# A change to a kernel

A Trainium2 kernel in raw Bass. Each change is traced through the code before it is run; then its result is given, and at the end why.

## The inputs

From the reference program:

~~~python
kernel_name = 'mk_prb_d1_jaxref_r8_2b400a'
_drawn_inputs = setup_inputs
def setup_inputs(seed: int=0):
    np.random.seed(seed)
    _w = jnp.asarray
    def _L0_attn_setup():
        import jax, jax.numpy as jnp
        import numpy as np
        B, S, D, H, F = (4, 1024, 128, 16, 64)
        DK = D // H
        EPS = 1e-06
        def _heads(x, W, b):
            y = jnp.einsum('bsd,de->bse', x, W) + b
            return y.reshape(x.shape[0], x.shape[1], H, DK).transpose(0, 2, 1, 3)
        key = jax.random.key(seed)
        ks = jax.random.split(key, 6)
        scale = 1.0 / np.sqrt(D)
        x = jax.random.normal(ks[0], (B, S, D), dtype=jnp.float32)
        Wq = jax.random.normal(ks[1], (D, D), dtype=jnp.float32) * scale
        Wk = jax.random.normal(ks[2], (D, D), dtype=jnp.float32) * scale
        Wv = jax.random.normal(ks[3], (D, D), dtype=jnp.float32) * scale
        Wo = jax.random.normal(ks[4], (D, D), dtype=jnp.float32) * scale
        rw = jax.random.normal(ks[5], (H, DK, F), dtype=jnp.float32) / np.sqrt(DK)
        zb = jnp.zeros((D,), dtype=jnp.float32)
        return {'x': x, 'Wq': Wq, 'bq': zb, 'Wk': Wk, 'bk': zb, 'Wv': Wv, 'bv': zb, 'Wo': Wo, 'bo': zb, 'rw': rw}
    _L0_attn_in = _L0_attn_setup()
    def _L0_ffn_setup():
        import jax, jax.numpy as jnp
        import numpy as np
        E, H, I = (8, 128, 512)
        B, S = (4, 256)
        key = jax.random.key(seed)
        k0, k1, k2, k3 = jax.random.split(key, 4)
        s = 0.02
        return {'hidden_states': jax.random.normal(k0, (B, S, H), dtype=jnp.float32), 'w1': jax.random.normal(k1, (E, H, I), dtype=jnp.float32) * s, 'b1': jnp.zeros((E, I), dtype=jnp.float32), 'w2': jax.random.normal(k2, (E, I, H), dtype=jnp.float32) * s, 'b2': jnp.zeros((E, H), dtype=jnp.float32), 'wr': jax.random.normal(k3, (H, E), dtype=jnp.float32) * s, 'br': jnp.zeros((E,), dtype=jnp.float32)}
    _L0_ffn_in = _L0_ffn_setup()
    _d = {'L0_attn_x': _L0_attn_in['x'], 'L0_attn_Wq': _L0_attn_in['Wq'], 'L0_attn_bq': _L0_attn_in['bq'], 'L0_attn_Wk': _L0_attn_in['Wk'], 'L0_attn_bk': _L0_attn_in['bk'], 'L0_attn_Wv': _L0_attn_in['Wv'], 'L0_attn_bv': _L0_attn_in['bv'], 'L0_attn_Wo': _L0_attn_in['Wo'], 'L0_attn_bo': _L0_attn_in['bo'], 'L0_attn_rw': _L0_attn_in['rw'], 'L0_ffn_w1': _L0_ffn_in['w1'], 'L0_ffn_b1': _L0_ffn_in['b1'], 'L0_ffn_w2': _L0_ffn_in['w2'], 'L0_ffn_b2': _L0_ffn_in['b2'], 'L0_ffn_wr': _L0_ffn_in['wr'], 'L0_ffn_br': _L0_ffn_in['br']}
    _x0 = _d['L0_attn_x']
    _d['L0_attn_x'] = jax.random.normal(jax.random.fold_in(jax.random.key(seed), 1), (16, 256, 128), dtype=_x0.dtype)
    del _x0
    return _d
def setup_inputs(seed=0):
    import zlib
    import numpy as np
    out = dict(_drawn_inputs(seed))
    spreads = {'L0_attn_bq': (0.0, 0.8),
     'L0_attn_bk': (0.0, 0.8),
     'L0_attn_bv': (0.0, 0.1),
     'L0_attn_bo': (0.0, 0.1),
     'L0_ffn_b1': (0.0, 0.636),
     'L0_ffn_b2': (0.0, 0.1),
     'L0_ffn_br': (0.0, 0.1)}
    factors = {}
    for name, (base, spread) in spreads.items():
        noise = np.random.default_rng([zlib.crc32(name.encode()), seed]).standard_normal(out[name].shape)
        drawn = base * np.exp(spread * noise) if base else spread * noise
        out[name] = jnp.asarray(drawn.astype(out[name].dtype))
    for name, factor in factors.items():
        out[name] = (out[name] * factor).astype(out[name].dtype)
    return out
~~~

## The kernel

This version passes the check below. Parts that the changes do not touch are left out, as marked.

~~~python
from contextlib import ExitStack
import concourse.bass as bass
from concourse import mybir
F32 = mybir.dt.float32
F32R = mybir.dt.float32r
BF16 = mybir.dt.bfloat16
I32 = mybir.dt.int32
ALU = mybir.AluOpType
ACT = mybir.ActivationFunctionType
AX = mybir.AxisListType
P = 128
D = 128
NBATCH, S = 16, 256
K = S // P
TILES = NBATCH * K
ROWS = NBATCH * S
H, DK, F = 16, 8, 64
G = 4
GH = H // G
GD = GH * DK
NC = H * F // P
HD = D // NC
E, I = 8, 512
IB = I // P
SLOTS = TILES + E - 1
XW = D + 2
CB = 2
CT = CB * K
CN = CB * S
CHUNKS = NBATCH // CB
VW = D + E
RT = 8
MERGED = 11
LATE = NBATCH - MERGED
AHEAD = 8
SLOT_RING = 10
Y_RING = 8
W1_RING = 4
X_RING = 4
H_RING = 4
HID = 3
REGS = 3
EARLY = 4
EARLY_X = {1: range(K * MERGED, K * MERGED + 3), 2: range(K * MERGED + 3, K * MERGED + 6), 3: range(K * MERGED + 6, TILES)}
NORM = [2] + [3] * (CHUNKS - 1)
COMP2 = D * E // P
BP = (2 * D + E) // E
CW = COMP2 + E
RW = 2 * XW
WX = I + IB
LN_EPS = 1e-5
EPS = 1e-6
def build(nc, x, Wq, bq, Wk, bk, Wv, bv, Wo, bo, rw, w1, b1, w2, b2, wr, br, out):
    ctx = ExitStack()
    with ctx:
        def sb(name, shape, dt):
            return ctx.enter_context(nc.sbuf_tensor(name, shape, dt))
        def sem(name):
            return ctx.enter_context(nc.semaphore(name))
        def strided(ap, dims):
            return bass.AP(ap.tensor, ap.offset, [list(ap.ap[0])] + [list(d) for d in dims])
        sorted_r = nc.dram_tensor("sorted_r", [SLOTS * P, RW], F32, kind="Internal").ap()
        w1x = nc.dram_tensor("w1x", [E * P, WX], F32, kind="Internal").ap()
        halves = sorted_r.rearrange("q (h w) -> (q h) w", h=2)
        ident = sb("ident", [P, P], F32)
        before = sb("before", [P, P], BF16)
# ... lines 67 to 80 left out
        ln_eps = sb("ln_eps", [P, 1], F32)
# ... lines 82 to 94 left out
        v_all = sb("v_all", [P, TILES, VW], F32)
# ... lines 96 to 110 left out
        warm = sb("warm", [P, 1], F32)
# ... lines 112 to 119 left out
        earlier = sb("earlier", [P, E, TILES], BF16)
# ... lines 121 to 124 left out
        first_slot = sb("first_slot", [P, E], F32)
        place_a = sb("place_a", [P, E, TILES], F32)
        place_b = sb("place_b", [P, E, TILES], F32)
        place_f = sb("place_f", [P, TILES], F32)
        place_i = sb("place_i", [P, TILES], I32)
        place_x = sb("place_x", [P, TILES], I32)
        place_r = sb("place_r", [P, TILES], I32)
        slot_no_i = sb("slot_no_i", [P, SLOTS], I32)
        slot_no = sb("slot_no", [P, SLOTS], F32)
        passed = sb("passed", [P, SLOTS, E], F32)
        expert_f = sb("expert_f", [P, SLOTS], F32)
        expert_no = sb("expert_no", [P, SLOTS], I32)
        gate_d = sb("gate_d", [P, TILES], F32)
        gate_e = sb("gate_e", [P, TILES], F32)
        gate_s = sb("gate_s", [P, TILES], F32)
        slot_rows = [sb(f"slot_rows{u}", [P, RW], F32) for u in range(SLOT_RING)]
        w1_slot = [sb(f"w1_slot{u}", [P, WX], F32) for u in range(W1_RING)]
        xsT = [sb(f"xsT{u}", [P, P], F32) for u in range(X_RING)]
        hidden_T = [q_all[:, u * I:(u + 1) * I] for u in range(H_RING)]
        y_sb = [k_all[:, u * D:(u + 1) * D] for u in range(Y_RING)]
        feat = [ctx.enter_context(nc.psum_tensor(f"feat{n}", [P, 1024], F32)) for n in range(2)]
        kv_ps_t = ctx.enter_context(nc.psum_tensor("kv_bank", [P, 512], F32))
        kt_ps_t = ctx.enter_context(nc.psum_tensor("kt_bank", [P, 512], F32))
        o_ps_t = ctx.enter_context(nc.psum_tensor("o_bank", [P, 512], F32))
        w_ps_t = ctx.enter_context(nc.psum_tensor("w_bank", [P, 512], F32))
        xnT_bank = [kv_ps_t[:, :], kt_ps_t[:, :]]
        q_bank = [feat[n][:, 0:CN] for n in range(2)]
        k_bank = [feat[n][:, CN:2 * CN] for n in range(2)]
        v_bank = [t[:, 0:K * VW].rearrange("p (k n) -> p k n", k=K) for t in (o_ps_t, w_ps_t)]
        rank_bank = w_ps_t[:, 0:E * TILES].rearrange("p (e t) -> p e t", e=E)
        count_bank = w_ps_t[:, E * TILES:E * TILES + E]
        kv_bank = kv_ps_t[:, 0:2 * (P + 1)].rearrange("p (a n) -> p a n", a=2)
        o_bank, kt_bank, wo_bank = o_ps_t[:, :], kt_ps_t[:, :], w_ps_t[:, 0:K * D]
        b1_bank = w_ps_t[:, 512 - E * IB:512]
        hid_bank = [feat[0][:, 0:I], feat[0][:, I:2 * I], feat[1][:, 0:I]]
        xsT_bank = [kv_ps_t[:, 0:P], feat[1][:, I:I + P]]
        y_bank = [o_ps_t[:, 0:D], kt_ps_t[:, 0:D]]
        zeroed = sem("zeroed")
        ones_made = sem("ones_made")
        eps_ready = sem("eps_ready")
        consts_ready = sem("consts_ready")
        rank_ready = sem("rank_ready")
        mask_ready = sem("mask_ready")
# ... lines 168 to 178 left out
        v_ps, v_saved = sem("v_ps"), sem("v_saved")
        v_spread = sem("v_spread")
        route, spread = sem("route"), sem("spread")
        counted, gate_in, gate_exp, placed = sem("counted"), sem("gate_in"), sem("gate_exp"), sem("placed")
        x_moved, r_moved = sem("x_moved"), sem("r_moved")
        kf_ps, qf_ps, kv_ps, turn_ps = sem("kf_ps"), sem("qf_ps"), sem("kv_ps"), sem("turn_ps")
        o_ps, pkT_ps, wo_ps = sem("o_ps"), sem("pkT_ps"), sem("wo_ps")
        k_act, k_dve, q_act, q_dve = sem("k_act"), sem("k_dve"), sem("q_act"), sem("q_dve")
        kv_ready, bias_ready, ka_ready, pk_ready = sem("kv_ready"), sem("bias_ready"), sem("ka_ready"), sem("pk_ready")
        inv_ready, tok_ready = sem("inv_ready"), sem("tok_ready")
        r_ready = sem("r_ready")
        slot_in = [sem(f"slot_in{u}") for u in range(SLOT_RING)]
        r_in = [sem(f"r_in{u}") for u in range(AHEAD)]
        w1_in = [sem(f"w1_in{u}") for u in range(W1_RING)]
        xsT_ps, xsT_ready = sem("xsT_ps"), sem("xsT_ready")
        hid_ps, hid_ready = sem("hid_ps"), sem("hid_ready")
        y_ps, y_gated, y_ready = sem("y_ps"), sem("y_gated"), sem("y_ready")
        y_out = [sem(f"y_out{u}") for u in range(Y_RING)]
        x_b = x.rearrange("b (p k) d -> b p (k d)", k=K)
        out_rows = out.rearrange("b s d -> (b s) d")
        def due(eng, s, n):
            if n > 0:
                eng.wait_ge(s, n)
        block = ctx.enter_context(nc.Block())
        @block.sync
        def _(sp):
            def load_x(c):
                sp.dma_start(x_all[:, CB * c:CB * (c + 1), :],
                             x_b[CB * c:CB * (c + 1)].rearrange("b p n -> p b n")).then_inc(x_in[c], 16)
            load_x(0)
# ... lines 209 to 226 left out
            sp.dma_start(sorted_r.rearrange("(j p) w -> p j w", p=P),
                         strided(ones_f[:, :], [(0, SLOTS), (1, RW)])).then_inc(filled, 16)
            sp.dma_start(w1x[:, 0:I], w1.rearrange("e p n -> (e p) n")).then_inc(w1x_in, 16)
            sp.dma_start(w2_sb[:, :].rearrange("p (e a d) -> p e a d", e=E, a=IB),
                         w2.rearrange("e (a p) d -> p e a d", p=P)).then_inc(w2_in, 16)
            sp.wait_ge(zeroed, 4)
# ... lines 233 to 237 left out
            sp.dma_start(w1x[:, I:WX].rearrange("(e p) a -> p e a", p=P),
                         b1_T[:, :].rearrange("p (e a) -> p e a", a=IB)).then_inc(w1x_in, 16)
            w1_reg = [sp.alloc_register(f"w1_of{n}") for n in range(2)]
            def load_w1(j):
                sp.reg_load(w1_reg[j % 2], expert_no[0:1, j:j + 1])
                e = sp.snap(w1_reg[j % 2], min_val=0, max_val=E - 1)
                due(sp, hid_ps, j - W1_RING + 1)
                due(sp, hid_ready, IB * (j - W1_RING + 1))
                sp.dma_start(w1_slot[j % W1_RING][:, :], w1x[bass.ds(e * P, P), :]).then_inc(w1_in[j % W1_RING], 16)
            def load_x_part(j):
                sp.dma_start(slot_rows[j][:, 0:XW], sorted_r[j * P:(j + 1) * P, 0:XW]).then_inc(slot_in[j], 16)
            def load_r_part(j):
                sp.dma_start(slot_rows[j][:, XW:RW], sorted_r[j * P:(j + 1) * P, XW:RW]).then_inc(r_in[j], 16)
            def load_slot(j):
                u = j % SLOT_RING
                due(sp, y_out[(j - SLOT_RING) % Y_RING], 16 * ((j - SLOT_RING) // Y_RING + 1))
                sp.dma_start(slot_rows[u][:, :], sorted_r[j * P:(j + 1) * P, :]).then_inc(slot_in[u], 16)
            sp.wait_ge(w1x_in, 32)
            sp.wait_ge(placed, 3)
            for j in range(W1_RING):
                load_w1(j)
            sp.wait_ge(x_moved, 16 * TILES)
            for j in range(AHEAD):
                load_x_part(j)
            sp.wait_ge(r_moved, 16 * LATE * K)
            for j in range(AHEAD):
                load_r_part(j)
                if j < 4:
                    load_w1(j + W1_RING)
            for j in range(AHEAD, SLOTS):
                load_w1(j)
                if j == AHEAD:
                    load_slot(j)
                    load_slot(j + 1)
                if j + 2 < SLOTS:
                    load_slot(j + 2)
        @block.gpsimd
        def _(pool):
            steps = [0]
            def then(ins):
                steps[0] += 1
                ins.then_inc(pool_step, 1)
                pool.wait_ge(pool_step, steps[0])
            pool.memset(ln_eps[:, :], LN_EPS).then_inc(eps_ready, 1)
            then(pool.memset(ident[:, :], 0.0))
            pool.affine_select(out=ident[:, :], in_=ident[:, :], compare_op=ALU.not_equal, fill=1.0, base=0,
                               pattern=[[-1, P]], channel_multiplier=1).then_inc(consts_ready, 1)
            pool.memset(ones_b[:, :], 1.0).then_inc(consts_ready, 1)
            def split_rows(c):
                then(pool.tensor_copy(comp_part[0][:, c], comp[:, c]))
                then(pool.tensor_tensor(comp[:, c], comp[:, c], comp_part[0][:, c], ALU.subtract))
                then(pool.tensor_copy(comp_part[1][:, c], comp[:, c]))
                then(pool.tensor_tensor(comp[:, c], comp[:, c], comp_part[1][:, c], ALU.subtract))
                return pool.tensor_copy(comp_part[2][:, c], comp[:, c])
            def normalise(c):
                pool.wait_ge(rstd_ready, c + 1)
                for t in range(c * CT, c * CT + NORM[c]):
                    ins = pool.tensor_scalar(rows_all[:, t, 0:D], x_all[:, t // K, (t % K) * D:(t % K + 1) * D],
                                             meanvar[:, t, 0:1], rstd[:, t:t + 1], ALU.subtract, ALU.mult)
                ins.then_inc(xn_ready, 1)
            pool.wait_ge(vr_in, 16 * 3)
            split_rows(slice(COMP2, CW)).then_inc(vr_parts, 1)
            normalise(0)
            then(pool.iota(rank_i[:, :, :], [[0, RT], [-1, E]], base=E, channel_multiplier=0))
# ... lines 302 to 304 left out
            pool.wait_ge(b_in, 16)
            split_rows(slice(0, COMP2)).then_inc(b_parts, 1)
            pool.memset(ones_f[:, :], 1.0).then_inc(ones_made, 1)
            for c in range(4, CHUNKS):
# ... lines 309 to 320 left out
            pool.tensor_copy(slot_no[:, :], slot_no_i[:, :]).then_inc(mask_ready, 1)
            pool.memset(rows_all[:, :, XW + D:RW], 0.0).then_inc(mask_ready, 1)
            pool.iota(rows_all[:, :, D + 1:XW].bitcast(I32), [[K * P, NBATCH], [1, K]], base=0, channel_multiplier=K) \
                .then_inc(mask_ready, 1)
            def out_bias(b):
                pool.wait_ge(kv_ready, 2 * (b + 1))
                due(pool, pk_ready, 2 * (b - 1))
                pool.tensor_scalar(o_bias[b % 2][:, :], kv_sum[b % 2][:, :], EPS, den_eps[:, 0:1], ALU.mult, ALU.add) \
                    .then_inc(bias_ready, 1)
            def spread_v(b):
                pool.wait_ge(v_saved, b + 1)
                due(pool, kv_ps, b - 1)
                pool.tensor_copy(v_ones[b % 2][:, :, :, 0:HD],
                                 v_all[:, K * b:K * (b + 1), 0:D].rearrange("p k (c d) -> p k c d", d=HD)).then_inc(v_spread, 1)
            def move_x(t):
                pool.indirect_dma_start(halves, bass.IndirectOffsetOnAxis(ap=place_x[:, t:t + 1], axis=0),
                                        rows_all[:, t, 0:XW], None).then_inc(x_moved, 16)
            def move_r(t):
                pool.indirect_dma_start(halves, bass.IndirectOffsetOnAxis(ap=place_r[:, t:t + 1], axis=0),
                                        rows_all[:, t, XW:RW], None).then_inc(r_moved, 16)
            def move_both(t):
                pool.indirect_dma_start(sorted_r, bass.IndirectOffsetOnAxis(ap=place_i[:, t:t + 1], axis=0),
                                        rows_all[:, t, :], None).then_inc(x_moved, 16)
            pool.wait_ge(bits_ready, 1)
            for b in range(2):
                spread_v(b)
            for b in range(NBATCH):
                out_bias(b)
                if b + 2 < NBATCH:
                    spread_v(b + 2)
                if b == 1:
                    pool.wait_ge(placed, 2)
                    pool.wait_ge(filled, 16)
                    pool.wait_ge(mask_ready, 10)
                if 1 <= b < 4:
                    for n, t in enumerate(EARLY_X[b]):
                        if n < 2:
                            pool.wait_ge((kf_ps, qf_ps)[n], b + 2)
                        move_x(t)
                if 4 <= b < 4 + MERGED:
                    pool.wait_ge(r_ready, b - 3)
                    for k in range(K):
                        pool.wait_ge((kf_ps, qf_ps)[k], b + 2)
                        move_both(K * (b - 4) + k)
            for b in range(MERGED, NBATCH):
                pool.wait_ge(r_ready, b + 1)
                for k in range(K):
                    move_r(K * b + k)
            def put(j):
                pool.wait_ge(y_ready, j + 1)
                pool.indirect_dma_start(out_rows, bass.IndirectOffsetOnAxis(ap=slot_rows[j % SLOT_RING][:, D + 1:XW].bitcast(I32), axis=0),
                                        y_sb[j % Y_RING], None, bounds_check=ROWS - 1, oob_is_err=False) \
                    .then_inc(y_out[j % Y_RING], 16)
            for j in range(SLOTS):
                put(j)
            for u in range(Y_RING):
                pool.wait_ge(y_out[u], 16 * ((SLOTS - 1 - u) // Y_RING + 1))
        @block.tensor
        def _(pe):
            def turn_rows(c):
                pe.wait_ge(xn_ready, c + 1)
                pe.wait_ge(xn_dve, c + 1)
                due(pe, xnT_ready, c - 1)
                for n in range(CT):
                    ins = pe.transpose(xnT_bank[c % 2][:, n * P:(n + 1) * P], rows_all[:, c * CT + n, 0:D], ident[:, :])
                ins.then_inc(xnT_ps, 1)
# ... lines 387 to 409 left out
            def k_features(b):
                s = b % 2
                due(pe, q_act, b)
                due(pe, q_dve, b)
                for k in range(K):
                    for g in range(G):
                        r = slice(GD * g, GD * (g + 1))
                        at = (g % 2) * 512 + k * GH * F
                        ins = pe.matmul(feat[g // 2][:, at:at + GH * F], k_all[r, b * S + k * P:b * S + (k + 1) * P],
                                        rw_bd[r, :], start=True, stop=True)
                ins.then_inc(kf_ps, 1)
            def q_features(b):
                pe.wait_ge(k_act, b + 1)
                pe.wait_ge(k_dve, b + 1)
                for half in range(2):
                    for g in range(G):
                        r = slice(GD * g, GD * (g + 1))
                        at = (g % 2) * 512 + half * S
                        ins = pe.matmul(feat[g // 2][:, at:at + S], rw_bd[r, half * P:(half + 1) * P],
                                        q_all[r, b * S:(b + 1) * S], start=True, stop=True)
                ins.then_inc(qf_ps, 1)
            def key_values(b):
                s = b % 2
                due(pe, kv_ready, 2 * b)
                pe.wait_ge(v_spread, b + 1)
                for par in range(2):
                    for k in range(K):
                        for j in range(G):
                            ins = pe.matmul(kv_bank[GD * j:GD * (j + 1), par, :], v_ones[s][:, k, 2 * j + par, :],
                                            k_feat[s][:, j * 2 * K + k * 2 + par, :], start=(k == 0), stop=(k == K - 1))
                ins.then_inc(kv_ps, 1)
            def turn(i):
                due(pe, ka_ready, i - 1)
                if i <= NBATCH:
                    pe.wait_ge(kv_ready, 2 * i)
                    for par in range(2):
                        ins = pe.transpose(kt_bank[:, par * P:(par + 1) * P], kv_T[(i - 1) % 2][:, par, :], ident[:, :])
                if i >= 3:
                    pe.wait_ge(tok_ready, i - 2)
                    for k in range(K):
                        ins = pe.transpose(kt_bank[:, S + k * P:S + (k + 1) * P], attn_tok[(i - 3) % 2][:, k, :], ident[:, :])
                ins.then_inc(turn_ps, 1)
            def outputs(b):
                s = b % 2
                pe.wait_ge(ka_ready, b + 1)
                pe.wait_ge(q_act, b + 1)
                pe.wait_ge(q_dve, b + 1)
                due(pe, tok_ready, b)
                for par in range(2):
                    for j in range(G):
                        ins = pe.matmul(o_bank[GD * j:GD * (j + 1), par * S:(par + 1) * S],
                                        ka[(b + 1) % 2][:, par * P + GD * j:par * P + GD * (j + 1)],
                                        q_feat[s][:, 2 * j + par, :], start=True, stop=True)
                ins.then_inc(o_ps, 1)
            def turn_outputs(b):
                pe.wait_ge(pk_ready, 2 * (b + 1))
                for k in range(K):
                    for par in range(2):
                        ins = pe.transpose(strided(o_bank[:, k * S + par * GD:k * S + par * GD + 1], [(2 * GD, G), (1, GD)]),
                                           pk[b % 2][:, par, k * P:(k + 1) * P], ident[:, :])
                ins.then_inc(pkT_ps, 1)
            def out_project(b):
                pe.wait_ge(ka_ready, b + 3)
                due(pe, r_ready, b)
                for k in range(K):
                    pe.matmul(wo_bank[:, k * D:(k + 1) * D], ones_b[:, :], bias_o, start=True, stop=False)
                    ins = pe.matmul(wo_bank[:, k * D:(k + 1) * D], ka[(b + 3) % 2][:, S + k * P:S + (k + 1) * P], wo_sb[:, :],
                                    start=False, stop=True)
                ins.then_inc(wo_ps, 1)
            pe.wait_ge(rw_in, 16 * H)
            pe.wait_ge(qk_saved, 2 * CHUNKS)
            for i in range(NBATCH):
                k_features(i)
                if i == 0:
# ... lines 484 to 490 left out
                    pe.wait_ge(b1_loaded, 16)
                    pe.transpose(b1_bank, b1_in[:, :], ident[0:E * IB, 0:E * IB]).then_inc(counted, 1)
                if i >= 2:
                    outputs(i - 2)
# ... lines 495 to 497 left out
                if i >= 4:
                    out_project(i - 4)
                q_features(i)
                if i >= 2:
                    turn_outputs(i - 2)
                if i >= 1:
                    turn(i)
                key_values(i)
            expert_reg = [pe.alloc_register(f"expert{n}") for n in range(REGS)]
            def read_expert(j):
                pe.reg_load(expert_reg[j % REGS], expert_no[0:1, j:j + 1])
            def expert_in(j):
                return pe.snap(expert_reg[j % REGS], min_val=0, max_val=E - 1)
            def turn_slot(j):
                pe.wait_ge(slot_in[j % SLOT_RING], 16 * (j // SLOT_RING + 1))
                due(pe, xsT_ready, j - 1)
                pe.transpose(xsT_bank[j % 2], slot_rows[j % SLOT_RING][:, 0:D], ident[:, :]).then_inc(xsT_ps, 1)
            def up(j):
                bank = hid_bank[j % HID]
                pe.wait_ge(w1_in[j % W1_RING], 16 * (j // W1_RING + 1))
                pe.wait_ge(xsT_ready, j + 1)
                due(pe, hid_ready, IB * (j - HID + 1))
                for a in range(IB):
                    ins = pe.matmul(bank[:, a * P:(a + 1) * P], w1_slot[j % W1_RING][:, a * P:(a + 1) * P], xsT[j % X_RING][:, :],
                                    start=True, stop=True)
                ins.then_inc(hid_ps, 1)
            def down(j):
                u, bank = j % H_RING, y_bank[j % 2]
                e = expert_in(j)
                pe.wait_ge(hid_ready, IB * (j + 1))
                if j - 2 < EARLY:
                    due(pe, y_gated, j - 1)
                else:
                    pe.wait_ge(y_ready, j - 1)
                pe.matmul(bank, ones_b[:, :], b2_rows[:, bass.ds(e * D, D)], start=True, stop=False)
                for a in range(IB):
                    ins = pe.matmul(bank, hidden_T[u][:, a * P:(a + 1) * P], w2_sb[:, bass.ds(e * IB * D + a * D, D)],
                                    start=False, stop=(a == IB - 1))
                ins.then_inc(y_ps, 1)
            pe.wait_ge(placed, 3)
            pe.wait_ge(b2_in, 16 * 3)
            pe.wait_ge(w2_in, 16)
            outputs(14)
            pe.wait_ge(kv_ready, 2 * NBATCH)
            turn_slot(0)
            out_project(12)
            pe.wait_ge(q_act, NBATCH)
            pe.wait_ge(q_dve, NBATCH)
            turn_slot(1)
            up(0)
            turn_outputs(14)
            turn(16)
            outputs(15)
            up(1)
            out_project(13)
            turn_slot(2)
            turn_outputs(15)
            turn(17)
            out_project(14)
            up(2)
            turn_slot(3)
            read_expert(0)
            turn(18)
            down(0)
            read_expert(1)
            turn_slot(4)
            out_project(15)
            pe.wait_ge(ka_ready, 18)
            for j in range(3, SLOTS):
                up(j)
                read_expert(j - 1)
                if j + 2 < SLOTS:
                    turn_slot(j + 2)
                down(j - 2)
            read_expert(SLOTS - 1)
            down(SLOTS - 2)
            down(SLOTS - 1)
        @block.scalar
        def _(act):
            act.wait_ge(eps_ready, 1)
            act.activation(warm[:, :], ln_eps[:, :], ACT.Sqrt)
            act.wait_ge(zeroed, 2)
            vr = comp[:, COMP2:CW]
# ... lines 581 to 583 left out
            def deviation(c):
                act.wait_ge(mv_ready, c + 1)
                t = slice(c * CT, (c + 1) * CT)
                act.activation(std[:, t], meanvar[:, t, 1], ACT.Sqrt, bias=ln_eps[:, 0:1]).then_inc(std_ready, 1)
            def save_xnT(c):
                act.wait_ge(xnT_ps, c + 1)
                due(act, v_ps, 2 * c - 2)
                act.activation(xnT[c % 2][:, :], xnT_bank[c % 2], ACT.Copy).then_inc(xnT_ready, 1)
            def save_qk(c, n):
                bank, bias, dst = ((q_bank, bq_col, q_all), (k_bank, bk_col, k_all))[n]
                act.wait_ge(qk_ps, 2 * c + n + 1)
                act.activation(dst[:, c * CN:(c + 1) * CN], bank[c % 2], ACT.Identity, bias=bias[:, 0:1]).then_inc(qk_saved, 1)
            def save_v(c, h):
                act.wait_ge(v_ps, 2 * c + h + 1)
                at = K * (CB * c + h)
                act.activation(v_all[:, at:at + K, :], v_bank[h], ACT.Copy) \
                    .then_inc(v_saved, 1)
# ... lines 601 to 617 left out
            def k_relu(b):
                s = b % 2
                act.wait_ge(kf_ps, b + 1)
                due(act, kv_ps, b - 1)
                act.activation(k_feat[s][:, 0:2 * GH, 0:P], feat[0][:, :].rearrange("p (c n) -> p c n", n=P), ACT.Relu) \
                    .then_inc(k_act, 1)
            def q_relu(b):
                s = b % 2
                act.wait_ge(qf_ps, b + 1)
                due(act, o_ps, b - 1)
                act.activation(q_feat[s][:, 0:NC // 2, :].rearrange("p c n -> p (c n)"), feat[0][:, :], ACT.Relu) \
                    .then_inc(q_act, 1)
            def save_outputs(b):
                s = b % 2
                act.wait_ge(o_ps, b + 1)
                act.wait_ge(bias_ready, b + 1)
                due(act, pkT_ps, b - 1)
                for par in range(2):
                    act.activation(pk[s][:, par, :], o_bank[:, par * S:(par + 1) * S], ACT.Identity,
                                   bias=o_bias[s][:, par:par + 1]).then_inc(pk_ready, 1)
            def save_turned(i):
                lo = 0 if i <= NBATCH else S
                hi = 2 * S if i >= 3 else S
                act.wait_ge(turn_ps, i)
                due(act, o_ps, i - 2)
                due(act, wo_ps, i - 4)
                act.activation(ka[i % 2][:, lo:hi], kt_bank[:, lo:hi], ACT.Copy).then_inc(ka_ready, 1)
            act.wait_ge(mask_ready, 10)
            for i in range(NBATCH):
                k_relu(i)
                if i == 0:
# ... lines 649 to 653 left out
                if i >= 1:
                    save_turned(i)
            def gelu(j):
                act.wait_ge(hid_ps, j + 1)
                due(act, y_ps, j - H_RING + 1)
                for a in range(IB):
                    act.activation(hidden_T[j % H_RING][:, a * P:(a + 1) * P], hid_bank[j % HID][:, a * P:(a + 1) * P], ACT.Gelu,
                                   bias=w1_slot[j % W1_RING][:, I + a:I + a + 1]).then_inc(hid_ready, 1)
            save_outputs(14)
            gelu(0)
            save_turned(16)
            save_outputs(15)
            gelu(1)
            save_turned(17)
            gelu(2)
            save_turned(18)
            for j in range(3, SLOTS):
                gelu(j)
        @block.vector
        def _(dve):
            dve.memset(rw_bd[:, :], 0.0).then_inc(zeroed, 1)
            dve.memset(comp[:, COMP2:CW], 0.0).then_inc(zeroed, 1)
            dve.memset(bias_vro[:, :].bitcast(F32), 0.0).then_inc(zeroed, 1)
            def row_stats(c):
                dve.wait_ge(x_in[c], 16)
                for t in range(c * CT, (c + 1) * CT):
                    ins = dve.bn_stats(stats[:, t, :], x_all[:, t // K, (t % K) * D:(t % K + 1) * D])
                ins.then_inc(stats_ready, 1)
                dve.wait_ge(stats_ready, c + 1)
                for t in range(c * CT, (c + 1) * CT):
                    ins = dve.bn_aggr(meanvar[:, t, :], stats[:, t, :])
                ins.then_inc(mv_ready, 1)
            def row_scale(c):
                dve.wait_ge(std_ready, c + 1)
                t = slice(c * CT, (c + 1) * CT)
                dve.reciprocal(rstd[:, t], std[:, t]).then_inc(rstd_ready, 1)
            steps = [0]
            def then(ins):
                steps[0] += 1
                ins.then_inc(route, 1)
                dve.wait_ge(route, steps[0])
# ... lines 695 to 708 left out
            def normalise(c):
                dve.wait_ge(rstd_ready, c + 1)
                for t in range(c * CT + NORM[c], (c + 1) * CT):
                    ins = dve.tensor_scalar(rows_all[:, t, 0:D], x_all[:, t // K, (t % K) * D:(t % K + 1) * D],
                                            meanvar[:, t, 0:1], rstd[:, t:t + 1], ALU.subtract, ALU.mult)
                ins.then_inc(xn_dve, 1)
# ... lines 715 to 736 left out
            then(dve.tensor_scalar(head_mask[:, 0:F], head_mask[:, F:P], -1.0, 1.0, ALU.mult, ALU.add))
            dve.tensor_scalar(den_eps[:, :], bit_f[:, 1:2], EPS, None, ALU.mult).then_inc(bits_ready, 1)
            def count_slots():
                dve.wait_ge(counted, 2)
                dve.tensor_copy(b1_T[:, :], b1_bank).then_inc(b1_ready, 1)
                then(dve.tensor_scalar(cnt_i[:, :], count_bank, float(P - 1), None, ALU.add))
                then(dve.tensor_scalar(tiles_i[:, :], cnt_i[:, :], 7, None, ALU.arith_shift_right))
                then(dve.tensor_copy(tiles_f[:, :], tiles_i[:, :]))
                then(dve.tensor_tensor_scan(tiles_upto[:, :], ones_f[:, 0:E], tiles_f[:, :], 0.0, ALU.mult, ALU.add))
                then(dve.tensor_tensor(first_slot[:, :], tiles_upto[:, :], tiles_f[:, :], ALU.subtract))
                then(dve.tensor_scalar(first_slot[:, :], first_slot[:, :], float(P), None, ALU.mult))
            def place_rows():
                then(dve.tensor_tensor(place_a[:, :, :], rank_bank, strided(first_slot[:, 0:1], [(1, E), (0, TILES)]),
                                       ALU.add))
                then(dve.tensor_tensor(place_b[:, :, :], place_a[:, :, :], onehot[:, :, :], ALU.mult))
                then(dve.tensor_reduce(place_f[:, :], place_b[:, :, :].rearrange("p e t -> p t e"), AX.X, ALU.add))
                then(dve.tensor_copy(place_i[:, :], place_f[:, :]))
                then(dve.tensor_tensor(place_x[:, :], place_i[:, :], place_i[:, :], ALU.add))
                dve.tensor_scalar(place_r[:, :], place_x[:, :], 1, None, ALU.add).then_inc(placed, 1)
                dve.wait_ge(gate_exp, 1)
                then(dve.tensor_scalar(gate_s[:, :], gate_e[:, :], 1.0, None, ALU.add))
                dve.reciprocal(rows_all[:, :, D], gate_s[:, :]).then_inc(placed, 1)
            def name_experts():
                then(dve.tensor_tensor(passed[:, :, :], strided(slot_no[:, 0:1], [(1, SLOTS), (0, E)]),
                                       strided(tiles_upto[:, 0:1], [(0, SLOTS), (1, E)]), ALU.is_ge))
                then(dve.tensor_reduce(expert_f[:, :], passed[:, :, :], AX.X, ALU.add))
                dve.tensor_scalar(expert_no[:, :], expert_f[:, :], float(E - 1), None, ALU.min).then_inc(placed, 1)
            def k_relu(b):
                s = b % 2
                dve.wait_ge(kf_ps, b + 1)
                due(dve, kv_ps, b - 1)
                dve.tensor_scalar(k_feat[s][:, 2 * GH:4 * GH, 0:P], feat[1][:, :].rearrange("p (c n) -> p c n", n=P),
                                  0.0, None, ALU.max).then_inc(k_dve, 1)
            def q_relu(b):
                s = b % 2
                dve.wait_ge(qf_ps, b + 1)
                due(dve, o_ps, b - 1)
                dve.tensor_scalar(q_feat[s][:, NC // 2:NC, :].rearrange("p c n -> p (c n)"), feat[1][:, :],
                                  0.0, None, ALU.max).then_inc(q_dve, 1)
            def residual(b):
                dve.wait_ge(wo_ps, b + 1)
                dve.tensor_tensor(rows_all[:, K * b:K * (b + 1), XW:XW + D], wo_bank.rearrange("p (k d) -> p k d", k=K),
                                  x_all[:, b, :].rearrange("p (k d) -> p k d", k=K), ALU.add).then_inc(r_ready, 1)
            def token_rows(b):
                s = b % 2
                dve.wait_ge(pkT_ps, b + 1)
                dve.reciprocal(inv_den[:, :].rearrange("p (c h) -> p c h", h=2),
                               strided(o_bank[:, HD:HD + 1], [(2 * HD, K * NC), (DK, 2)])).then_inc(inv_ready, 1)
                dve.wait_ge(inv_ready, b + 1)
                due(dve, turn_ps, b + 1)
                dve.tensor_tensor(strided(attn_tok[s][:, 0, 0:1], [(HD, K * NC), (DK, 2), (1, DK)]),
                                  strided(o_bank[:, 0:1], [(2 * HD, K * NC), (DK, 2), (1, DK)]),
                                  strided(inv_den[:, 0:1], [(2, K * NC), (1, 2), (0, DK)]), ALU.mult).then_inc(tok_ready, 1)
            def mask_kv(b):
                s = b % 2
                dve.wait_ge(kv_ps, b + 1)
                due(dve, turn_ps, b - 1)
                due(dve, bias_ready, b - 1)
                for par in range(2):
                    dve.scalar_tensor_tensor(out=kv_T[s][:, par, :], in0=kv_bank[:, par, 0:P],
                                             scalar=kv_bank[:, par, P:P + 1], in1=head_mask[:, :],
                                             op0=ALU.add, op1=ALU.mult,
                                             accum_out=kv_sum[s][:, par:par + 1]).then_inc(kv_ready, 1)
            dve.wait_ge(mask_ready, 10)
            for i in range(NBATCH):
                k_relu(i)
                if i >= 4:
                    residual(i - 4)
                q_relu(i)
                if i >= 2:
                    token_rows(i - 2)
                mask_kv(i)
                if i == 0:
# ... lines 810 to 812 left out
                if i == 2:
                    name_experts()
            def save_xsT(j):
                dve.wait_ge(xsT_ps, j + 1)
                due(dve, hid_ps, j - X_RING + 1)
                dve.tensor_copy(xsT[j % X_RING][:, :], xsT_bank[j % 2]).then_inc(xsT_ready, 1)
            def gate_y(j):
                dve.wait_ge(y_ps, j + 1)
                dve.tensor_scalar(y_sb[j % Y_RING], y_bank[j % 2], slot_rows[j % SLOT_RING][:, D:D + 1], None,
                                  ALU.mult).then_inc(y_gated, 1)
            def add_res(j):
                dve.wait_ge(y_gated, j + 1)
                dve.wait_ge(r_in[j], 16)
                dve.tensor_tensor(y_sb[j % Y_RING], y_sb[j % Y_RING], slot_rows[j % SLOT_RING][:, XW:XW + D], ALU.add) \
                    .then_inc(y_ready, 1)
            def finish_y(j):
                dve.wait_ge(y_ps, j + 1)
                if j < AHEAD:
                    dve.wait_ge(r_in[j], 16)
                due(dve, y_out[j % Y_RING], 16 * (j // Y_RING))
                dve.scalar_tensor_tensor(out=y_sb[j % Y_RING], in0=y_bank[j % 2],
                                         scalar=slot_rows[j % SLOT_RING][:, D:D + 1], in1=slot_rows[j % SLOT_RING][:, XW:XW + D],
                                         op0=ALU.mult, op1=ALU.add).then_inc(y_ready, 1)
            save_xsT(0)
            residual(12)
            save_xsT(1)
            token_rows(14)
            residual(13)
            save_xsT(2)
            token_rows(15)
            residual(14)
            save_xsT(3)
            gate_y(0)
            save_xsT(4)
            residual(15)
            for j in range(3, SLOTS):
                if j + 2 < SLOTS:
                    save_xsT(j + 2)
                if j - 2 < EARLY:
                    gate_y(j - 2)
                else:
                    finish_y(j - 2)
                if j == EARLY + 1:
                    for n in range(EARLY):
                        add_res(n)
            finish_y(SLOTS - 2)
            finish_y(SLOTS - 1)
_NAMES = ["x", "Wq", "bq", "Wk", "bk", "Wv", "bv", "Wo", "bo", "rw", "w1", "b1", "w2", "b2", "wr", "br"]
def kernel(L0_attn_x, L0_attn_Wq, L0_attn_bq, L0_attn_Wk, L0_attn_bk, L0_attn_Wv, L0_attn_bv, L0_attn_Wo, L0_attn_bo,
# ... lines 862 to 869 left out
    for name, a in zip(_NAMES, given):
        a = np.ascontiguousarray(a)
        arrays[f"in_{name}"] = a
        args.append(nc.dram_tensor(f"in_{name}", a.shape, mybir.dt.from_np(a.dtype), kind="ExternalInput").ap())
    out = nc.dram_tensor("out", [NBATCH, S, D], F32, kind="ExternalOutput").ap()
# ... lines 875 to 878 left out
~~~

## The check

Each version is built for the chip and then run in the instruction-level simulator with its race detector on. The run must end, and the outputs must be finite and agree with the reference within bounds. A version can fail by a data race, a semaphore race, a deadlock, NaN or inf, wrong values, a read of memory that it has not written, or a refusal by the build. The simulator fills memory that was never written with NaN and refuses most reads of bytes that still belong to an earlier tile.

## Change 1, to the kernel above

~~~diff
--- before.py
+++ after.py
@@ -30,18 +30,20 @@
 CHUNKS = NBATCH // CB
 VW = D + E
 RT = 8
-MERGED = 11
+MERGED = 10
 LATE = NBATCH - MERGED
-AHEAD = 8
-SLOT_RING = 10
-Y_RING = 8
+AHEAD = 10
+FIRST = 2
+SLOT_RING = 14
+Y_RING = 12
 W1_RING = 4
 X_RING = 4
 H_RING = 4
 HID = 3
+TAIL = 5
 REGS = 3
-EARLY = 4
-EARLY_X = {1: range(K * MERGED, K * MERGED + 3), 2: range(K * MERGED + 3, K * MERGED + 6), 3: range(K * MERGED + 6, TILES)}
+EARLY = 7
+EARLY_X = {2: 3, 3: 3, 4: 1, 5: 1, 6: 1, 7: 1, 8: 1, 9: 1}
 NORM = [2] + [3] * (CHUNKS - 1)
 COMP2 = D * E // P
 BP = (2 * D + E) // E
@@ -137,7 +139,9 @@
         gate_d = sb("gate_d", [P, TILES], F32)
         gate_e = sb("gate_e", [P, TILES], F32)
         gate_s = sb("gate_s", [P, TILES], F32)
-        slot_rows = [sb(f"slot_rows{u}", [P, RW], F32) for u in range(SLOT_RING)]
+        slots_all = sb("slots_all", [P, AHEAD, RW], F32)
+        v_flat = v_all[:, :, :].rearrange("p t n -> p (t n)")
+        slot_rows = [slots_all[:, u, :] if u < AHEAD else v_flat[:, (u - AHEAD) * RW:(u - AHEAD + 1) * RW] for u in range(SLOT_RING)]
         w1_slot = [sb(f"w1_slot{u}", [P, WX], F32) for u in range(W1_RING)]
         xsT = [sb(f"xsT{u}", [P, P], F32) for u in range(X_RING)]
         hidden_T = [q_all[:, u * I:(u + 1) * I] for u in range(H_RING)]
@@ -156,9 +160,9 @@
         kv_bank = kv_ps_t[:, 0:2 * (P + 1)].rearrange("p (a n) -> p a n", a=2)
         o_bank, kt_bank, wo_bank = o_ps_t[:, :], kt_ps_t[:, :], w_ps_t[:, 0:K * D]
         b1_bank = w_ps_t[:, 512 - E * IB:512]
-        hid_bank = [feat[0][:, 0:I], feat[0][:, I:2 * I], feat[1][:, 0:I]]
-        xsT_bank = [kv_ps_t[:, 0:P], feat[1][:, I:I + P]]
-        y_bank = [o_ps_t[:, 0:D], kt_ps_t[:, 0:D]]
+        hid_banks = [feat[0][:, 0:I], feat[0][:, I:2 * I], feat[1][:, 0:I]]
+        xsT_bank = [feat[1][:, I:I + P], kv_ps_t[:, 0:P]]
+        y_banks = [o_ps_t[:, 0:D], kt_ps_t[:, 0:D], feat[1][:, 0:D]]
         zeroed = sem("zeroed")
         ones_made = sem("ones_made")
         eps_ready = sem("eps_ready")
@@ -188,7 +192,8 @@
         inv_ready, tok_ready = sem("inv_ready"), sem("tok_ready")
         r_ready = sem("r_ready")
         slot_in = [sem(f"slot_in{u}") for u in range(SLOT_RING)]
-        r_in = [sem(f"r_in{u}") for u in range(AHEAD)]
+        x_part_in = [sem(f"x_part_in{n}") for n in range(2)]
+        r_in = sem("r_in")
         w1_in = [sem(f"w1_in{u}") for u in range(W1_RING)]
         xsT_ps, xsT_ready = sem("xsT_ps"), sem("xsT_ready")
         hid_ps, hid_ready = sem("hid_ps"), sem("hid_ready")
@@ -199,6 +204,16 @@
         def due(eng, s, n):
             if n > 0:
                 eng.wait_ge(s, n)
+        def hid_bank(j):
+            return hid_banks[j % 2 if j < TAIL else (j - TAIL + 2) % HID]
+        def y_bank(j):
+            return y_banks[2 if j < TAIL - 2 else j % 2]
+        def rows_in(eng, j):
+            if j < AHEAD:
+                eng.wait_ge(x_part_in[0 if j < FIRST else 1], 16)
+            else:
+                u = j % SLOT_RING
+                eng.wait_ge(slot_in[u], 16 * (j // SLOT_RING + (0 if u < AHEAD else 1)))
         block = ctx.enter_context(nc.Block())
         @block.sync
         def _(sp):
@@ -244,10 +259,13 @@
                 due(sp, hid_ps, j - W1_RING + 1)
                 due(sp, hid_ready, IB * (j - W1_RING + 1))
                 sp.dma_start(w1_slot[j % W1_RING][:, :], w1x[bass.ds(e * P, P), :]).then_inc(w1_in[j % W1_RING], 16)
-            def load_x_part(j):
-                sp.dma_start(slot_rows[j][:, 0:XW], sorted_r[j * P:(j + 1) * P, 0:XW]).then_inc(slot_in[j], 16)
-            def load_r_part(j):
-                sp.dma_start(slot_rows[j][:, XW:RW], sorted_r[j * P:(j + 1) * P, XW:RW]).then_inc(r_in[j], 16)
+            def load_x_part(n):
+                js = slice(0, FIRST) if n == 0 else slice(FIRST, AHEAD)
+                sp.dma_start(slots_all[:, js, 0:XW],
+                             sorted_r[js.start * P:js.stop * P, 0:XW].rearrange("(j p) w -> p j w", p=P)).then_inc(x_part_in[n], 16)
+            def load_r_part():
+                sp.dma_start(slots_all[:, 0:AHEAD, XW:RW],
+                             sorted_r[0:AHEAD * P, XW:RW].rearrange("(j p) w -> p j w", p=P)).then_inc(r_in, 16)
             def load_slot(j):
                 u = j % SLOT_RING
                 due(sp, y_out[(j - SLOT_RING) % Y_RING], 16 * ((j - SLOT_RING) // Y_RING + 1))
@@ -257,18 +275,18 @@
             for j in range(W1_RING):
                 load_w1(j)
             sp.wait_ge(x_moved, 16 * TILES)
-            for j in range(AHEAD):
-                load_x_part(j)
+            for n in range(2):
+                load_x_part(n)
+            for j in range(W1_RING, AHEAD):
+                load_w1(j)
             sp.wait_ge(r_moved, 16 * LATE * K)
-            for j in range(AHEAD):
-                load_r_part(j)
-                if j < 4:
-                    load_w1(j + W1_RING)
+            load_r_part()
+            sp.wait_ge(v_spread, NBATCH)
             for j in range(AHEAD, SLOTS):
-                load_w1(j)
                 if j == AHEAD:
                     load_slot(j)
                     load_slot(j + 1)
+                load_w1(j)
                 if j + 2 < SLOTS:
                     load_slot(j + 2)
         @block.gpsimd
@@ -344,25 +362,32 @@
             pool.wait_ge(bits_ready, 1)
             for b in range(2):
                 spread_v(b)
+            moved = [0]
             for b in range(NBATCH):
                 out_bias(b)
                 if b + 2 < NBATCH:
                     spread_v(b + 2)
-                if b == 1:
+                if b == 2:
                     pool.wait_ge(placed, 2)
                     pool.wait_ge(filled, 16)
                     pool.wait_ge(mask_ready, 10)
-                if 1 <= b < 4:
-                    for n, t in enumerate(EARLY_X[b]):
-                        if n < 2:
-                            pool.wait_ge((kf_ps, qf_ps)[n], b + 2)
-                        move_x(t)
+                pace = [(kf_ps, b + 2), (qf_ps, b + 2), (kv_ps, b + 2)]
                 if 4 <= b < 4 + MERGED:
                     pool.wait_ge(r_ready, b - 3)
                     for k in range(K):
-                        pool.wait_ge((kf_ps, qf_ps)[k], b + 2)
+                        pool.wait_ge(*pace[k])
                         move_both(K * (b - 4) + k)
-            for b in range(MERGED, NBATCH):
+                for n in range(EARLY_X.get(b, 0)):
+                    pool.wait_ge(*pace[n if b < 4 else K])
+                    move_x(K * MERGED + moved[0])
+                    moved[0] += 1
+                if 4 + MERGED <= b:
+                    pool.wait_ge(r_ready, b - 3)
+                    for k in range(K):
+                        if b + 1 < NBATCH:
+                            pool.wait_ge(*pace[k])
+                        move_r(K * (b - 4) + k)
+            for b in range(NBATCH - 4, NBATCH):
                 pool.wait_ge(r_ready, b + 1)
                 for k in range(K):
                     move_r(K * b + k)
@@ -509,24 +534,29 @@
             def expert_in(j):
                 return pe.snap(expert_reg[j % REGS], min_val=0, max_val=E - 1)
             def turn_slot(j):
-                pe.wait_ge(slot_in[j % SLOT_RING], 16 * (j // SLOT_RING + 1))
+                rows_in(pe, j)
                 due(pe, xsT_ready, j - 1)
                 pe.transpose(xsT_bank[j % 2], slot_rows[j % SLOT_RING][:, 0:D], ident[:, :]).then_inc(xsT_ps, 1)
             def up(j):
-                bank = hid_bank[j % HID]
+                bank = hid_bank(j)
                 pe.wait_ge(w1_in[j % W1_RING], 16 * (j // W1_RING + 1))
                 pe.wait_ge(xsT_ready, j + 1)
-                due(pe, hid_ready, IB * (j - HID + 1))
+                if j == TAIL:
+                    pe.wait_ge(y_gated, TAIL - 2)
+                else:
+                    due(pe, hid_ready, IB * (j - 1 if j <= TAIL + 1 else j - HID + 1))
                 for a in range(IB):
                     ins = pe.matmul(bank[:, a * P:(a + 1) * P], w1_slot[j % W1_RING][:, a * P:(a + 1) * P], xsT[j % X_RING][:, :],
                                     start=True, stop=True)
                 ins.then_inc(hid_ps, 1)
             def down(j):
-                u, bank = j % H_RING, y_bank[j % 2]
+                u, bank = j % H_RING, y_bank(j)
                 e = expert_in(j)
                 pe.wait_ge(hid_ready, IB * (j + 1))
-                if j - 2 < EARLY:
-                    due(pe, y_gated, j - 1)
+                if j < TAIL - 2:
+                    due(pe, y_gated, j)
+                elif j - 2 < EARLY:
+                    pe.wait_ge(y_gated, j - 1)
                 else:
                     pe.wait_ge(y_ready, j - 1)
                 pe.matmul(bank, ones_b[:, :], b2_rows[:, bass.ds(e * D, D)], start=True, stop=False)
@@ -537,33 +567,40 @@
             pe.wait_ge(placed, 3)
             pe.wait_ge(b2_in, 16 * 3)
             pe.wait_ge(w2_in, 16)
+            pe.wait_ge(q_act, NBATCH)
+            pe.wait_ge(q_dve, NBATCH)
+            turn_slot(0)
             outputs(14)
             pe.wait_ge(kv_ready, 2 * NBATCH)
-            turn_slot(0)
+            turn_slot(1)
+            turn(16)
+            up(0)
             out_project(12)
-            pe.wait_ge(q_act, NBATCH)
-            pe.wait_ge(q_dve, NBATCH)
-            turn_slot(1)
-            up(0)
             turn_outputs(14)
-            turn(16)
+            up(1)
+            turn_slot(2)
+            out_project(13)
             outputs(15)
-            up(1)
-            out_project(13)
-            turn_slot(2)
-            turn_outputs(15)
-            turn(17)
-            out_project(14)
             up(2)
             turn_slot(3)
             read_expert(0)
+            down(0)
+            turn(17)
+            turn_outputs(15)
+            up(3)
+            turn_slot(4)
+            read_expert(1)
+            down(1)
+            out_project(14)
+            turn_slot(5)
             turn(18)
-            down(0)
-            read_expert(1)
-            turn_slot(4)
+            up(4)
+            turn_slot(6)
+            read_expert(2)
+            down(2)
             out_project(15)
-            pe.wait_ge(ka_ready, 18)
-            for j in range(3, SLOTS):
+            read_expert(3)
+            for j in range(5, SLOTS):
                 up(j)
                 read_expert(j - 1)
                 if j + 2 < SLOTS:
@@ -657,17 +694,19 @@
                 act.wait_ge(hid_ps, j + 1)
                 due(act, y_ps, j - H_RING + 1)
                 for a in range(IB):
-                    act.activation(hidden_T[j % H_RING][:, a * P:(a + 1) * P], hid_bank[j % HID][:, a * P:(a + 1) * P], ACT.Gelu,
+                    act.activation(hidden_T[j % H_RING][:, a * P:(a + 1) * P], hid_bank(j)[:, a * P:(a + 1) * P], ACT.Gelu,
                                    bias=w1_slot[j % W1_RING][:, I + a:I + a + 1]).then_inc(hid_ready, 1)
+            act.activation(warm[:, :], ln_eps[:, :], ACT.Gelu)
             save_outputs(14)
+            save_turned(16)
             gelu(0)
-            save_turned(16)
+            gelu(1)
             save_outputs(15)
-            gelu(1)
+            gelu(2)
             save_turned(17)
-            gelu(2)
+            gelu(3)
             save_turned(18)
-            for j in range(3, SLOTS):
+            for j in range(4, SLOTS):
                 gelu(j)
         @block.vector
         def _(dve):
@@ -818,34 +857,36 @@
                 dve.tensor_copy(xsT[j % X_RING][:, :], xsT_bank[j % 2]).then_inc(xsT_ready, 1)
             def gate_y(j):
                 dve.wait_ge(y_ps, j + 1)
-                dve.tensor_scalar(y_sb[j % Y_RING], y_bank[j % 2], slot_rows[j % SLOT_RING][:, D:D + 1], None,
+                dve.tensor_scalar(y_sb[j % Y_RING], y_bank(j), slot_rows[j % SLOT_RING][:, D:D + 1], None,
                                   ALU.mult).then_inc(y_gated, 1)
             def add_res(j):
                 dve.wait_ge(y_gated, j + 1)
-                dve.wait_ge(r_in[j], 16)
+                dve.wait_ge(r_in, 16)
                 dve.tensor_tensor(y_sb[j % Y_RING], y_sb[j % Y_RING], slot_rows[j % SLOT_RING][:, XW:XW + D], ALU.add) \
                     .then_inc(y_ready, 1)
             def finish_y(j):
                 dve.wait_ge(y_ps, j + 1)
-                if j < AHEAD:
-                    dve.wait_ge(r_in[j], 16)
                 due(dve, y_out[j % Y_RING], 16 * (j // Y_RING))
-                dve.scalar_tensor_tensor(out=y_sb[j % Y_RING], in0=y_bank[j % 2],
+                dve.scalar_tensor_tensor(out=y_sb[j % Y_RING], in0=y_bank(j),
                                          scalar=slot_rows[j % SLOT_RING][:, D:D + 1], in1=slot_rows[j % SLOT_RING][:, XW:XW + D],
                                          op0=ALU.mult, op1=ALU.add).then_inc(y_ready, 1)
             save_xsT(0)
+            save_xsT(1)
             residual(12)
-            save_xsT(1)
             token_rows(14)
+            save_xsT(2)
             residual(13)
-            save_xsT(2)
-            token_rows(15)
-            residual(14)
             save_xsT(3)
             gate_y(0)
+            token_rows(15)
             save_xsT(4)
+            gate_y(1)
+            residual(14)
+            save_xsT(5)
+            save_xsT(6)
+            gate_y(2)
             residual(15)
-            for j in range(3, SLOTS):
+            for j in range(5, SLOTS):
                 if j + 2 < SLOTS:
                     save_xsT(j + 2)
                 if j - 2 < EARLY:
~~~

### Trace

1. The hunks in order.
 - Constants: MERGED 10 (LATE 6), AHEAD 10, FIRST 2, SLOT_RING 14, Y_RING 12, TAIL 5, EARLY 7, and EARLY_X becomes counts per b.
 - `slot_rows`: 0..9 are slices of `slots_all`, 10..13 slices of `v_all`.
 - PSUM: `hid_banks`, `xsT_bank` swapped, `y_banks` gains `feat[1][:, 0:D]`.
 - Semaphores: `x_part_in[2]`, one `r_in`; helpers `hid_bank(j)`, `y_bank(j)`, `rows_in`.
 - SP: two x-part DMAs, one r-part DMA, a wait on `v_spread`, load order.
 - Pool: pacing and order of the moves.
 - PE: waits in `up` and `down`, new tail order, `ka_ready` 18 wait removed.
 - ACT: a Gelu on `warm`, tail reordered.
 - DVE: `r_in` wait changed, tail reordered.

2. Space and shapes. RW = 260 floats. `slots_all` is 10*260*4 = 10400 bytes, equal to the ten old tensors. Slots 10..13 take 4*260 = 1040 floats of `v_all`, which has 32*136 = 4352. `y_sb` needs 12*128 = 1536 columns of `k_all`, which has 4096. All operands stay fp32 in SBUF or PSUM. The x-part DMA has p, j, w on both sides: [128,2,130], then [128,8,130]; the r part is [128,10,130]. All legal.

3. Can a load into `v_all` meet a live reader? `load_slot(10)` follows `sp.wait_ge(v_spread, NBATCH)`, so all 16 `spread_v` copies have completed. Each of those waited on `v_saved`, which orders ACT's writes. The routing columns feed placement and gates; SP has passed `placed` 3, raised after the `gate_exp` wait and reciprocal. The routing reads themselves are in left-out lines, partly unseen. On the printed lines the alias is ordered.

4. Pool moves. Merged: b = 4..13 moves t = 0..19. Early x: 3+3+1*6 = 12 tiles, t = 20..31. `x_moved` reaches 16*32 = 512 as SP wants. Late r: b=14 gives 20,21; b=15 gives 22,23; the last loop, b=12..15, gives 24..31. That is 12 moves, 16*12 = 192 = 16*LATE*K. The first early move is at b=2 behind `placed` 2, `filled`, `mask_ready` 10.

5. Do the pacing waits lock the pool? At b=3 the third wait is `kv_ps` 5, thus `key_values(4)`. It needs `v_spread` 5, issued at b=2, and `save_outputs(2)`, whose `bias_ready` 3 came at b=2. At b=9 `kv_ps` 11 behaves alike. At b=14, `kf_ps` 16 and `qf_ps` 16 need PE iteration 15, whose `turn_outputs(13)` comes after `q_features(15)`; `out_bias(14)` is already issued. At b=15, `r_ready` 12 is `residual(11)`, in DVE's loop. Every x move is issued by b=13, before any tail dependency.

6. PE tail against ACT and DVE.
 - `turn_slot(0)`: feat[1] second bank, freed by `q_dve` 16.
 - `outputs(14)`: `ka_ready` 15, `tok_ready` 14, both from the loops.
 - `turn_slot(1)`: kv bank after `kv_ready` 32. `turn(16)`: `ka_ready` 15, `tok_ready` 14.
 - `up(0)`, `out_project(12)` (`r_ready` 12), `turn_outputs(14)` (`pk_ready` 30 from ACT's first tail save).
 - `up(1)` needs `xsT_ready` 2, DVE's second tail step. `out_project(13)` needs `ka_ready` 16 and `residual(12)`.
 - `outputs(15)` needs `tok_ready` 15 from `token_rows(14)`. `up(2)` needs `save_xsT(2)` and `gelu(0)`.
 - `down(0)`; `turn(17)`; `turn_outputs(15)` needs `pk_ready` 32, after `gelu(1)`, whose `hid_ps` 2 is raised.
 - `up(3)` needs `save_xsT(3)`, after `residual(13)`, and `gelu(1)`. `down(1)` needs `gate_y(0)`.
 - `out_project(14)` needs `save_turned(17)`, behind `gelu(2)`. `turn(18)` needs `token_rows(15)`, fed by `pkT_ps` 16.
 - `up(4)` needs `save_xsT(4)`, `gelu(2)` and `load_w1(4)`, which needs only `hid_ready` 4. `down(2)` needs `gate_y(1)`.
 - `out_project(15)` needs `save_turned(18)` behind `gelu(3)`, and `residual(14)`.
 Each producer precedes its consumer without a cycle.

7. Hidden banks. j=0..4 use 0,1,0,1,0; j=5 uses 2; j=6,7,8 use 0,1,2. `up(2)` waits 4, `up(4)` waits 12. `up(6)` waits 20, covering `gelu(4)`. `up(7)` waits 20, covering `gelu(3)`. `up(8)` waits 24, covering `gelu(5)`. Bank 2's earlier tenant is y of 0..2, and `up(5)` waits `y_gated` 3. DVE reaches `gate_y(2)` after `save_xsT(6)`, whose `turn_slot(6)` precedes. Closed.

8. Does dropping `pe.wait_ge(ka_ready, 18)` expose kt? `down(3)` writes kt; `out_project(15)` waits `ka_ready` b+3 = 18 first. `down(4)` writes the o bank, last read by `token_rows(15)`; `turn(18)` waited `tok_ready` 16. `down(5)` waits `y_gated` 4, `down(8)` 7, and `down(9)` `y_ready` 8, exactly `finish_y(7)` after seven `add_res`. `down(1)` and `down(2)` wait 1 and 2 for the shared bank.

9. xsT banks: `turn_slot(2)` waits `xsT_ready` 1 and `turn_slot(5)` waits 4, so the previous reader of the same bank is done. The ring of four xsT buffers is held by `hid_ps` j-3.

10. SP progress. `load_w1(9)` waits `hid_ready` 24, `gelu(5)`; PE iterations 5..7 use slots up to 9, all in the x parts, and nothing there needs `r_in`. Then `r_moved` comes after `residual(15)`, before DVE's loop. DVE's j=8 trip takes `save_xsT(10)`, fed by `load_slot(10)`; then `gate_y(6)` and `add_res` 0..6. `load_slot(14)` at SP's j=12 needs put(0), which those `add_res` allow. `load_w1(12)` needs `gelu(8)`, which needs `y_ps` 5. No cycle.

11. Ring arithmetic. `load_slot(10)`: (-4)//12+1 = 0, no wait. `load_slot(14)`: `y_out[0]` 16. `load_slot(38)`: 24 gives `y_out[0]` 48. `rows_in`: j=10 gives 16, j=14 gives 16, j=24 gives 32, j=28 gives 32, matching the loads counted on each semaphore. Can put(j-2) help fill the `y_out` count for put(j-14)? `finish_y(j-2)` waits put(j-14)'s full count first, so no mixing.

12. `finish_y(7..9)` has no `r_in` wait of its own; `add_res(0)` on DVE already passed `r_in` 16 at j=8, before `finish_y(7)` at j=9. Later slots arrive through `slot_in`, PE, `y_ps`. The r-part DMA writes columns XW onward while PE or DVE may read 0:D or D: disjoint bytes.

13. Registers: `read_expert(3)` reuses the register of expert 0 after `down(0)`; `read_expert(4)` follows `down(1)`. The extra Gelu reads `ln_eps`, finite, and rewrites `warm` on the same engine; by then ACT has waited `qf_ps`, which PE raises after waiting `k_act`, an increment of ACT instructions later than the first write of `warm`, and no printed line reads `warm`.

14. Weighing: no fault followed from any place. The riskiest new access is the load into `v_all`, closed by `sp.wait_ge(v_spread, NBATCH)`; next is `up(5)` on y's old bank, closed by `y_gated` 3. The forecast is that the version passes, with the unseen routing reads as the residual doubt.

Verdict before the run: it passes the check (chance of passing: 88 in 100).

### Result

The version passed the check. It also gave the right result on a Trainium2 chip.

## Why change 1 passed

A near version failed with a data race:

~~~text
PsumBankConflict: PSUM bank conflict (core 0): DVE READ(feat1) and the earlier PE WRITE(feat1) both use PSUM bank 3, partitions 0-31, and nothing orders them: the earlier instruction is PE instruction #964 and engine DVE is only synchronized with PE instructions through #953.
Prior Instruction I-2478 :  PE Matmult wait:S[xsT_ready]>=3 out=[dt.float32@feat1_set+512:[[1024, 128], [1, 128]]] in=[dt.float32@ident_set:[[128, 128], [1, 128]], dt.float32@slots_all_set+1040:[[3120, 128], [1, 128]]] start_tensor_calc=True stop_tensor_calc=True is_transpose=True tile_size=(128, 128) tile_position=(0, 0)  update:S[xsT_ps]++1
[cut]
~~~

From that version to this one (the hunks that bear on the fault; 4 others are left out):

~~~diff
--- before.py
+++ after.py
@@ -41,6 +41,7 @@
 H_RING = 4
 HID = 3
+TAIL = 5
 REGS = 3
-EARLY = AHEAD
+EARLY = 7
 EARLY_X = {2: 3, 3: 3, 4: 1, 5: 1, 6: 1, 7: 1, 8: 1, 9: 1}
 NORM = [2] + [3] * (CHUNKS - 1)
@@ -159,7 +161,7 @@
         o_bank, kt_bank, wo_bank = o_ps_t[:, :], kt_ps_t[:, :], w_ps_t[:, 0:K * D]
         b1_bank = w_ps_t[:, 512 - E * IB:512]
-        hid_bank = [feat[0][:, 0:I], feat[0][:, I:2 * I], feat[1][:, 0:I]]
+        hid_banks = [feat[0][:, 0:I], feat[0][:, I:2 * I], feat[1][:, 0:I]]
         xsT_bank = [feat[1][:, I:I + P], kv_ps_t[:, 0:P]]
-        y_bank = [feat[1][:, I + P:I + P + D], kv_ps_t[:, P:P + D]]
+        y_banks = [o_ps_t[:, 0:D], kt_ps_t[:, 0:D], feat[1][:, 0:D]]
         zeroed = sem("zeroed")
         ones_made = sem("ones_made")
@@ -203,4 +205,8 @@
             if n > 0:
                 eng.wait_ge(s, n)
+        def hid_bank(j):
+            return hid_banks[j % 2 if j < TAIL else (j - TAIL + 2) % HID]
+        def y_bank(j):
+            return y_banks[2 if j < TAIL - 2 else j % 2]
         def rows_in(eng, j):
             if j < AHEAD:
@@ -532,8 +539,11 @@
                 pe.transpose(xsT_bank[j % 2], slot_rows[j % SLOT_RING][:, 0:D], ident[:, :]).then_inc(xsT_ps, 1)
             def up(j):
-                bank = hid_bank[j % HID]
+                bank = hid_bank(j)
                 pe.wait_ge(w1_in[j % W1_RING], 16 * (j // W1_RING + 1))
                 pe.wait_ge(xsT_ready, j + 1)
-                due(pe, hid_ready, IB * (j - HID + 1))
+                if j == TAIL:
+                    pe.wait_ge(y_gated, TAIL - 2)
+                else:
+                    due(pe, hid_ready, IB * (j - 1 if j <= TAIL + 1 else j - HID + 1))
                 for a in range(IB):
                     ins = pe.matmul(bank[:, a * P:(a + 1) * P], w1_slot[j % W1_RING][:, a * P:(a + 1) * P], xsT[j % X_RING][:, :],
@@ -541,9 +551,11 @@
                 ins.then_inc(hid_ps, 1)
             def down(j):
-                u, bank = j % H_RING, y_bank[j % 2]
+                u, bank = j % H_RING, y_bank(j)
                 e = expert_in(j)
                 pe.wait_ge(hid_ready, IB * (j + 1))
-                if j - 2 < EARLY:
-                    due(pe, y_gated, j - 1)
+                if j < TAIL - 2:
+                    due(pe, y_gated, j)
+                elif j - 2 < EARLY:
+                    pe.wait_ge(y_gated, j - 1)
                 else:
                     pe.wait_ge(y_ready, j - 1)
@@ -846,5 +858,5 @@
             def gate_y(j):
                 dve.wait_ge(y_ps, j + 1)
-                dve.tensor_scalar(y_sb[j % Y_RING], y_bank[j % 2], slot_rows[j % SLOT_RING][:, D:D + 1], None,
+                dve.tensor_scalar(y_sb[j % Y_RING], y_bank(j), slot_rows[j % SLOT_RING][:, D:D + 1], None,
                                   ALU.mult).then_inc(y_gated, 1)
             def add_res(j):
@@ -856,5 +868,5 @@
                 dve.wait_ge(y_ps, j + 1)
                 due(dve, y_out[j % Y_RING], 16 * (j // Y_RING))
-                dve.scalar_tensor_tensor(out=y_sb[j % Y_RING], in0=y_bank[j % 2],
+                dve.scalar_tensor_tensor(out=y_sb[j % Y_RING], in0=y_bank(j),
                                          scalar=slot_rows[j % SLOT_RING][:, D:D + 1], in1=slot_rows[j % SLOT_RING][:, XW:XW + D],
                                          op0=ALU.mult, op1=ALU.add).then_inc(y_ready, 1)
~~~

The place most easily broken is a PSUM bank shared by the transposed rows and the expert output that DVE reads to gate it. In the near version `xsT_bank[0]` and `y_bank[0]`, `feat[1][:, I + P:I + P + D]`, both lie in the second half of feat1.

The printed PE transpose writes `feat1_set+512` after `xsT_ready>=3` and reads `slots_all_set+1040`. 1040 = 4*260, so it is `turn_slot(4)`. The message gives only "DVE READ(feat1)" for the other side. That is likely `gate_y(0)`: if the near version has the PE order printed for this one, then after `down(0)` PE issues 2 transposes in `turn(17)`, 4 in `turn_outputs(15)`, 4 matmuls in `up(3)` and 1 in `turn_slot(4)`. That is 11, the distance from #953 to #964. Nothing makes `turn_slot(4)` wait for `y_gated`.

The rule is in the message and on the PSUM page: a bank and quadrant are shared even when columns are disjoint.

Here `y_banks = [o_ps_t[:, 0:D], kt_ps_t[:, 0:D], feat[1][:, 0:D]]` keeps y out of both xsT banks. The early y's use feat1's first half, which `hid_bank(j)` leaves free until j = 5. `pe.wait_ge(y_gated, TAIL - 2)` then guards `up(5)`, and `due(pe, y_gated, j)` guards `down(1)` and `down(2)`.

The trace in hindsight. The forecast was right. Steps 7 and 8 carried it: the bank sequence 0,1,0,1,0,2, the `y_gated` 3 wait at `up(5)`, and the waits 1, 2, 4, 7 and `y_ready` 8 recount correctly.

Step 9 tested each xsT bank only against its earlier xsT reader. It never asked whether a y read shares that bank, the near version's fault.

Step 6 is false in "`load_w1(4)`, which needs only `hid_ready` 4": the code also has `due(sp, hid_ps, j - W1_RING + 1)`, value 1, and SP first waits `x_moved` 512. The conclusion stands.

Step 3 rested partly on left-out routing reads. The pass settles that doubt for the simulator; the correct chip result agrees.

To carry over. When PSUM tiles are moved in an engine-overlapped tail, list every tenant of each 2 KiB bank, and check that each PE write is ordered, one way or the other, with the VectorE or ScalarE reads of any other tenant in the same quadrant, disjoint columns included.
